# A change to a kernel

A Trainium2 kernel in raw Bass. Each change is traced through the code before it is run; then its result is given, and at the end why.

## The inputs

The reference program's inputs, by name, type and shape:

~~~text
L0_attn_a_x: float32 [8, 256, 128]
L0_attn_a_Mq: float32 [128, 512]
L0_attn_a_Mk: float32 [128, 512]
L0_attn_a_Mv: float32 [128, 128]
L0_attn_b_wq: float32 [128, 128]
L0_attn_b_w_down: float32 [128, 64]
L0_attn_b_wk_up: float32 [64, 128]
L0_attn_b_wv_up: float32 [64, 128]
L0_attn_b_wo: float32 [128, 128]
L0_ffn_w_gate: float32 [128, 8]
L0_ffn_b_gate: float32 [8]
L0_ffn_W1: float32 [8, 128, 512]
L0_ffn_b1: float32 [8, 512]
L0_ffn_W2: float32 [8, 512, 128]
L0_ffn_b2: float32 [8, 128]
~~~

## The kernel

This version passes the check below. Parts that the changes do not touch are left out, as marked.

~~~python
from contextlib import ExitStack
import numpy as np
import concourse.bass as bass
from concourse import mybir
ALU = mybir.AluOpType
ACT = mybir.ActivationFunctionType
AX = mybir.AxisListType
F32 = mybir.dt.float32
BF16 = mybir.dt.bfloat16
I32 = mybir.dt.int32
U32 = mybir.dt.uint32
P = 128
D = 128
B = 8
T = 256
NT = B * T // P
# ... lines 17 to 20 left out
RT = T // HA
SCALE_A = 1.0 / 8.0
NE = 8
MLP = 512
MC = MLP // P
# ... lines 26 to 31 stand in the diff
PAGE = 32
NPG = T // PAGE
SCALE_B = float(1.0 / np.sqrt(np.float32(DB)))
MASKED = -1e30
class Chain:
    def __init__(self, eng, sem):
        self.eng, self.sem, self.base, self.k = eng, sem, 0, 0
    def inc(self, ins):
        ins.then_inc(self.sem, 1)
        self.k += 1
    def wait(self):
        self.eng.wait_ge(self.sem, self.base + self.k)
# ... lines 44 to 48 left out
def build(nc, x_in, Mq_in, Mk_in, Mv_in, wq_in, wdown_in, wkup_in, wvup_in, wo_in,
          wg_in, bg_in, W1_in, b1_in, W2_in, b2_in, cst_in, sel_in, out, xs_dram):
    with ExitStack() as ctx:
        def sb(name, shape, dt=F32):
            return ctx.enter_context(nc.sbuf_tensor(name, shape, dt))
# ... lines 54 to 60 stand in the diff
        def const(name):
            a, b = CST[name]
            return cst[:, a:b]
        ident = const("ident")
# ... lines 65 to 71 left out
        xb = sb("xb", [D, 2, T])
# ... lines 73 to 76 left out
        E = sb("E", [P, 4, 2, 2, T])
# ... lines 78 to 88 left out
        zeros = sb("zeros", [P, D])
        lg = sb("lg", [P, 2, NE])
        lmax = sb("lmax", [P, 2])
        lsub = sb("lsub", [P, NT, NE])
        lexp = sb("lexp", [P, NT, NE])
        route_p = sb("route_p", [P, 2, NT])
# ... lines 95 to 99 left out
        above = sb("above", [P, NE, NT])
        tiles = sb("tiles", [P, 4, NE])
        place = sb("place", [P, 2, NE])
        mine = sb("mine", [P, 2, NE])
        pos_f = sb("pos_f", [P, 2])
        pos = sb("pos", [P, NT], U32)
        posb = sb("posb", [P, 2, 2], U32)
        past = sb("past", [P, SLOTS, NE])
        expert_f = sb("expert_f", [P, SLOTS])
        expert = sb("expert", [P, SLOTS], I32)
        skip = sb("skip", [P, NE])
# ... lines 111 to 122 stand in the diff
        wdown = sb("wdown", [D, LAT])
# ... lines 124 to 132 stand in the diff
        Vb = sb("Vb", [P, 2, 2, HB, 32])
        nm = sb("nm", [P, 2, HB])
        nmr = sb("nmr", [P, 2, HB])
        ms = sb("ms", [P, 2, P], BF16)
        mT = sb("mT", [P, 2, P], BF16)
        rsum = sb("rsum", [P, 2, HB])
        OTb = vs[:, :, :, :, :].rearrange("p s h c n -> p (s h c n)").rearrange(
            "p (a q t) -> p a q t", a=2, t=T)
        spare = OT[:, :, :, :, :].rearrange("p h j s i -> p (h j s i)").rearrange("p (k u c) -> p k u c", k=2, u=2)
        att, attT = spare[:, 0, :, :], spare[:, 1, :, :]
        qT = QT[:, :, :, :].rearrange("p a j t -> p (a j t)").bitcast(BF16).rearrange(
            "p (a n t) -> p a n t", a=2, t=T)
        kT = keys[:, :].bitcast(BF16).rearrange("p (a n h t) -> p a n h t", a=2, h=2, t=T)
        Eb = E[:, :, :, :, :].rearrange("p s h c q -> p (s h c q)")[:, 0:2 * 3 * 512].rearrange(
            "p (a k c) -> p a k c", a=2, c=512)
        pb = [ctx.enter_context(nc.psum_tensor(f"bank{i}", [P, 512], F32)) for i in range(4)]
        S4 = ctx.enter_context(nc.psum_tensor("S4", [P, 4, 512], F32))
        S = [S4[:, 0:2, :], S4[:, 2:4, :]]
        loaded = sem("loaded")
        x_loaded = [sem(f"x_loaded{g}") for g in range(4)]
        stored = sem("stored")
        norm = []
        for n in range(4):
            norm.append({k: sem(f"n{n}_{k}") for k in
                         ("stats", "go", "mv", "vareps", "rstd", "xn", "xt", "xnT")})
        a_xb = sem("a_xb")
        a_proj = sem("a_proj")
        a_evd = sem("a_evd")
        a_eva = sem("a_eva")
        a_scores = sem("a_scores")
        a_max = sem("a_max")
        a_exp = sem("a_exp")
        a_rden = sem("a_rden")
        a_vs = sem("a_vs")
        a_av = sem("a_av")
        a_ot = sem("a_ot")
        a_f = sem("a_f")
        a_x = sem("a_x")
        ffn = []
        for n in range(2):
            ffn.append({k: sem(f"f{n}_{k}") for k in
                        ("logits", "chain", "chain1", "chain2", "exp", "counts", "rank", "totals", "pos", "go",
                         "table", "scat0", "scat1",
                         "in0", "in1", "xt", "xgT", "h", "hb", "ht", "hT", "y", "yo",
                         "out0", "out1", "x")})
        gathered = [sem(f"gathered{c}") for c in range(B)]
        bs = {k: sem(f"b_{k}") for k in
              ("const", "chain0", "zero", "xb", "p1", "latT", "turnq", "p2", "turnk", "v", "vb", "chain", "split", "rep", "tq", "qT", "tk",
               "kT", "kTa", "s", "max", "mchain", "ms", "mt", "mT", "st", "exp", "pv", "ot", "on", "rsum", "att",
               "at", "attT", "y", "x")}
        b_loaded = sem("b_loaded")
        sel_loaded = sem("sel_loaded")
# ... lines 185 to 193 stand in the diff
                copies.append((t[:, :, u, :, 48:64], mask))
        copies.append((identb[:, :], ident))
# ... lines 196 to 201 stand in the diff
        def waits(eng, s, value):
            if not isinstance(value, int) or value > 0:
                eng.wait_ge(s, value)
        def live(tile):
            return not isinstance(tile, int) or 0 <= tile < SLOTS
        def there(b):
            return not isinstance(b, int) or 0 <= b < B
        def b_rounds(eng, round_):
# ... lines 210 to 214 left out
            for b in range(5, B + 1):
# ... lines 216 to 219 left out
        def b_parts(eng, chain, p, k):
# ... lines 221 to 225 left out
            if k == 0:
                flat = [turn[:, j, :, :, :].rearrange("p i u c -> p (i u c)") for j in range(2)]
                chain.inc(eng.tensor_tensor(rest[:, :, :, :].rearrange("p i u c -> p (i u c)"), flat[0], flat[1], ALU.add))
            for i in range(2):
                if k == 0:
                    chain.inc(eng.tensor_tensor(part(i, 0), view(turn[:, 0, :, :, :], i), view(turn[:, 1, :, :, :], i),
                                                ALU.add))
                elif k == 1:
                    chain.inc(eng.tensor_tensor(part(i, 1), view(rest, i), part(i, 0), ALU.subtract))
                    chain.inc(eng.tensor_tensor(view(rest2, i), view(rest, i), part(i, 0), ALU.subtract))
                else:
                    chain.inc(eng.tensor_tensor(part(i, 2), view(rest2, i), part(i, 1), ALU.subtract))
            chain.wait()
# ... lines 239 to 253 stand in the diff
        def _(sp):
            for g in range(4):
                sp.dma_start(x[:, 4 * g:4 * g + 4, :], x_view[:, 4 * g:4 * g + 4, :]).then_inc(x_loaded[g], 16)
            sp.dma_start(cst[:, :], cst_in).then_inc(loaded, 16)
# ... lines 258 to 264 stand in the diff
            sp.dma_start(wkv[:, D:2 * D], wvup_in).then_inc(b_loaded, 16)
            sp.dma_start(wo[:, :], wo_in).then_inc(b_loaded, 16)
            sp.dma_start(wg[:, :], wg_in).then_inc(w_loaded, 16)
            sp.dma_start(bg[:, :], bg_in.unsqueeze(0).to_broadcast([P, NE])).then_inc(w_loaded, 16)
            sp.dma_start(W1[:, :, :], W1_in.rearrange("e d m -> d e m")).then_inc(w_loaded, 16)
# ... lines 270 to 278 stand in the diff
                sp.wait_ge(f["scat1"], 16 * NT // 2)
# ... lines 280 to 295 stand in the diff
            sp.wait_ge(stored, 16 * B)
        def evacuate_a(eng, p, i, bank):
            copy = eng.tensor_copy if eng.engine == mybir.EngineType.DVE else eng.copy
            j0 = 4 * bank
# ... lines 300 to 311 left out
        def _(dve):
            def norm_stats(n, c, p):
                s = norm[n]
                for u in range(2):
                    dve.bn_stats(stat[:, p, u, :], x[:, bass.ds(c * 2 + u, 1), :].squeeze(1)).then_inc(s["stats"], 1)
                dve.wait_ge(s["stats"], c * 2 + 2)
                dve.sem_inc(s["go"], 1)
# ... lines 319 to 321 left out
            def norm_apply(n, c, p):
                s = norm[n]
                dve.wait_ge(s["rstd"], c + 1)
                if own(n, c):
                    if n == 1:
                        dve.wait_ge(copied, len(copies))
                elif isinstance(c, int) and c < 2:
                    if n > 0:
                        dve.wait_ge(norm[n - 1]["xt"], B)
                        if n == 2:
                            dve.wait_ge(ffn[0][f"scat{p}"], 16 * (NT // 2 - 2))
                else:
                    dve.wait_ge(s["xt"], c - 1)
                    if n % 2:
                        dve.wait_ge(ffn[n // 2][f"scat{p}"], (c - p) * 16)
# ... lines 337 to 342 stand in the diff
                chain = Chain(dve, f["chain1"])
                chain.restart(c * 7)
                dve.wait_ge(f["logits"], c + 1)
                chain.link(dve.tensor_tensor(lg[:, :, :], bank[:, 0:2 * NE].rearrange("p (t e) -> p t e", e=NE),
                                             bg[:, :].unsqueeze(1).to_broadcast([P, 2, NE]), ALU.add))
                chain.link(dve.tensor_reduce(lmax[:, :], lg[:, :, :], AX.X, ALU.max))
                lmb = lmax[:, :].unsqueeze(2).to_broadcast([P, 2, NE])
                chain.inc(dve.tensor_tensor(lsub[:, bass.ds(c * 2, 2), :], lg[:, :, :], lmb, ALU.subtract))
                chain.link(dve.tensor_tensor(cand[:, :, :], lg[:, :, :], lmb, ALU.is_equal))
                chain.link(dve.tensor_tensor(cand[:, :, :], cand[:, :, :],
                                             const("order").unsqueeze(1).to_broadcast([P, 2, NE]), ALU.mult))
                chain.link(dve.tensor_reduce(cmax[:, :], cand[:, :, :], AX.X, ALU.max))
                chain.link(dve.tensor_tensor(onehot[:, :, :], cand[:, :, :],
                                             cmax[:, :].unsqueeze(2).to_broadcast([P, 2, NE]), ALU.is_equal))
                assert chain.k == 7
                dve.tensor_tensor(pair[:, :], onehot[:, 0, :], onehot[:, 1, :], ALU.add).then_inc(f["counts"], 1)
            def route_places(n, c, p, bank):
                f = ffn[n]
# ... lines 361 to 363 left out
                chain.link(dve.tensor_tensor(place[:, 0, :], bank[:, 2 * NE:3 * NE], const("region"), ALU.add))
                chain.link(dve.tensor_tensor(place[:, 1, :], place[:, 0, :], onehot[:, 0, :], ALU.add))
                chain.link(dve.tensor_tensor(mine[:, :, :], place[:, :, :], onehot[:, :, :], ALU.mult))
                chain.link(dve.tensor_reduce(pos_f[:, :], mine[:, :, :], AX.X, ALU.add))
                last = dve.tensor_copy(pos[:, bass.ds(c * 2, 2)], pos_f[:, :])
                if not own(2 * n + 1, c):
                    last = dve.tensor_copy(posb[:, p, :], pos_f[:, :])
                last.then_inc(f["pos"], 1)
# ... lines 372 to 377 left out
            def a_norm(c):
                if there(c): norm_apply(0, c, c % 2)
                if there(c + 1):
                    dve.wait_ge(x_loaded[(c + 1) // 2], 16)
# ... lines 382 to 387 stand in the diff
            dve.wait_ge(x_loaded[1], 16)
            norm_stats(0, 2, 0)
            norm_apply(0, 1, 1)
            def a_evacuate(b, p, i):
                dve.wait_ge(a_proj, b * 5 + 2 * i + 1)
                evacuate_a(dve, p, i, 0).then_inc(a_evd, 1)
            def a_step(b, hp, p, lag, nxt):
# ... lines 395 to 407 left out
                if isinstance(b, int) and 4 * b + hp + 2 < B:
                    if 4 * b + hp + 3 < B:
# ... lines 410 to 428 left out
            def a_add(b, bank=pb[3]):
                dve.wait_ge(a_f, b + 1)
                xs = x[:, bass.ds(b * 2, 2), :]
# ... lines 432 to 460 left out
            def ffn_table(n):
                f = ffn[n]
# ... lines 463 to 465 left out
                link(dve.tensor_tensor(above[:, :, :], pb[3][:, 3 * NE:4 * NE].unsqueeze(2).to_broadcast([P, NE, NT]),
                                       const("steps").unsqueeze(1).to_broadcast([P, NE, NT]), ALU.is_gt))
                link(dve.tensor_reduce(tiles[:, 0, :], above[:, :, :], AX.X, ALU.add))
                link(dve.tensor_tensor_scan(tiles[:, 1, :], const("ones")[:, 0:NE], tiles[:, 0, :], 0.0,
                                            ALU.mult, ALU.add))
                chain.inc(dve.tensor_tensor(past[:, :, :],
                                            const("slots").unsqueeze(2).to_broadcast([P, SLOTS, NE]),
                                            tiles[:, 1, :].unsqueeze(1).to_broadcast([P, SLOTS, NE]), ALU.is_ge))
                link(dve.tensor_scalar(skip[:, :], tiles[:, 0, :], -float(P), float(REGION), ALU.mult, ALU.add))
                chain.inc(dve.tensor_reduce(expert_f[:, :], past[:, :, :], AX.X, ALU.add))
                link(dve.tensor_tensor(skipped[:, :, 0:NE - 1], past[:, :, 0:NE - 1],
                                       skip[:, 0:NE - 1].unsqueeze(1).to_broadcast([P, SLOTS, NE - 1]), ALU.mult))
                chain.inc(dve.tensor_scalar(expert[:, :], expert_f[:, :], float(NE - 1), None, ALU.min))
                link(dve.tensor_reduce(row_f[:, :], skipped[:, :, 0:NE - 1], AX.X, ALU.add))
                dve.scalar_tensor_tensor(out=row[:, :], in0=const("slots"), scalar=float(P), in1=row_f[:, :],
                                         op0=ALU.mult, op1=ALU.add).then_inc(f["table"], 1)
            def ffn_weights(n):
                f = ffn[n]
                chain = Chain(dve, f["chain"])
                chain.restart(9)
                dve.wait_ge(f["exp"], 2)
                chain.link(dve.tensor_reduce(route_p[:, 1, :], lexp[:, :, :], AX.X, ALU.add))
                chain.link(dve.reciprocal(route_p[:, 0, :], route_p[:, 1, :]))
# ... lines 489 to 500 stand in the diff
                        waits(dve, f["ht"], s - 1)
                        dve.tensor_tensor(hb[:, par, :], S4[:, par, :], b1[:, bass.ds(e, 1), :].squeeze(1), ALU.add
                                          ).then_inc(f["hb"], 1)
                    if live(s - 2):
                        e2 = dve.value_load(expert[0:1, bass.ds(s - 2, 1)], min_val=0, max_val=NE - 1)
                        dve.wait_ge(f["y"], s - 1)
                        if isinstance(s, int):
                            waits(dve, f[f"out{par}"], 16 * ((s - 2) // 2))
                        else:
                            dve.wait_ge(f[f"out{par}"], (s - 2 - par) * 8)
                        dve.tensor_tensor(yo[:, par, :], pb[1 + par][:, 0:D], b2[:, bass.ds(e2, 1), :].squeeze(1),
                                          ALU.add).then_inc(f["yo"], 1)
# ... lines 513 to 521 stand in the diff
            ffn_table(0)
            ffn_weights(0)
            ffn_tiles(0)
            def b_turn(b, i, src, done):
                dve.wait_ge(bs["latT"] if i == 0 else bs["v"], b + 1)
                cos = const("cos").rearrange("p (u d) -> p u d", u=2)
                sin = const("sin").rearrange("p (u r) -> p u r", u=2)
                for u in range(2):
                    v = src(u).rearrange("p (h d) -> p h d", d=DB)
                    o = [turn[:, k, i, u, :].rearrange("p (h d) -> p h d", d=DB) for k in range(2)]
                    c = cos[:, u, :].unsqueeze(1).to_broadcast([P, HB, DB])
                    sn = sin[:, u, 0:DB].unsqueeze(1).to_broadcast([P, HB, DB])
# ... lines 534 to 541 left out
            def b_repeat(b, p):
                dve.wait_ge(bs["split"], b + 1)
                waits(dve, bs["tk"], b * 2 - 2)
                for t, hi, mid in ((qs, (0, 1), (2, 3)), (ks, (0, 2), (1, 3))):
                    v = t[:, p, :, :, :].rearrange("p u h c -> p (u h) c")
                    dst = v[:, :, 8 * hi[1]:8 * hi[1] + 32].rearrange("p n (m d) -> p n m d", d=8)[:, :, 0:4:3, :]
                    dve.tensor_copy(dst, v[:, :, 0:8].unsqueeze(2).to_broadcast([P, 2 * HB, 2, 8]))
                    last = dve.tensor_copy(v[:, :, 8 * mid[1]:8 * mid[1] + 8], v[:, :, 8 * mid[0]:8 * mid[0] + 8])
                last.then_inc(bs["rep"], 1)
            def b_max(b, q):
                if q == 0:
                    waits(dve, bs["ms"], b)
# ... lines 554 to 561 left out
            def b_normal(b, u):
# ... lines 563 to 566 left out
                waits(dve, bs["at"], b)
                dve.tensor_tensor(att[:, u, :].rearrange("p (h d) -> p h d", d=DB), o[:, :, 0:DB],
                                  rsum[:, u, :].unsqueeze(2).to_broadcast([P, HB, DB]), ALU.mult
# ... lines 570 to 578 left out
            def b_round(b, p):
# ... lines 580 to 614 left out
                if l:
                    dve.wait_ge(bs["at"], b)
# ... lines 617 to 640 left out
            for c in range(B + 1):
                if c < B:
                    ffn_add(0, c)
                    dve.wait_ge(ffn[0]["x"], 2 * c + 2)
# ... lines 645 to 654 left out
            dve.sem_inc(bs["split"], 1)
# ... lines 656 to 658 left out
            for h in range(B, B + 2):
                router_first(1, h)
                router_second(1, h)
            dve.wait_ge(ffn[1]["chain1"], 7 * B)
            dve.sem_inc(ffn[1]["exp"], 1)
            ffn_table(1)
            ffn_weights(1)
            ffn_tiles(1)
            for c in range(B):
                ffn_add(1, c)
        @block.scalar
        def _(act):
            def norm_out(n, c, p, bank):
                s = norm[n]
                act.wait_ge(s["xt"], c + 1)
# ... lines 674 to 679 left out
                act.copy(dst, bank[:, 0:T].rearrange("p (t c) -> p t c", t=2)).then_inc(s["xnT"], 1)
# ... lines 681 to 685 left out
            def a_step(b, hp, p, lag, nxt):
# ... lines 687 to 691 left out
                for h in range(2):
                    for c in range(2):
                        k = 2 * h + c
                        last = act.activation(E[:, hp, h, c, :], S[hp % 2][:, h, c * T:(c + 1) * T], ACT.Exp,
# ... lines 696 to 701 left out
                if isinstance(b, int) and 4 * b + hp + 2 < B:
                    norm_out(0, 4 * b + hp + 2, hp % 2, pb[3])
                if isinstance(b, int) and 4 * b + hp < len(copies):
                    if 4 * b + hp == 0:
                        act.wait_ge(loaded, 64)
                        act.wait_ge(sel_loaded, 16)
                    act.copy(*copies[4 * b + hp]).then_inc(copied, 1)
# ... lines 709 to 719 left out
                a_step(7, hp, 1, True, False)
            def ffn_exp(n):
                f = ffn[n]
                act.wait_ge(f["exp"], 1)
# ... lines 724 to 742 stand in the diff
            ffn_tiles(0)
            def b_latent(b):
                act.wait_ge(bs["p1"], b + 1)
                waits(act, bs["p2"], b)
                act.copy(latT[:, :], pb[0][0:LAT, T:2 * T]).then_inc(bs["latT"], 1)
            def b_v(b, p):
                act.wait_ge(bs["p2"], b + 1)
                src = pb[0][:, :].rearrange("p (u i h d) -> p u i h d", u=2, i=2, d=DB)
                waits(act, bs["vb"], b - 1)
# ... lines 752 to 760 left out
            def b_exp(b, q):
                act.wait_ge(bs["st"], b * 4 + q + 1)
                waits(act, bs["pv"], b * 4 + q - 1)
                act.activation(Eb[:, q % 2, :, :], S4[:, 0:3, :], ACT.Exp, scale=SCALE_B).then_inc(bs["exp"], 1)
            def b_outT(b, p, q):
                act.wait_ge(bs["pv"], b * 4 + q + 1)
                act.copy(OTb[:, p, q, :], pb[1][:, 0:T]).then_inc(bs["ot"], 1)
# ... lines 768 to 797 left out
            for c in range(B):
                norm_out(2, c, c % 2, pb[2 + c % 2])
                if c in (0, 2): b_latent(c // 2)
                if c in (1, 4): b_v(c // 3, c // 3)
            b_rounds(act, b_round)
            norm_out(3, B - 1, 1, pb[2])
            ffn_exp(1)
# ... lines 805 to 810 stand in the diff
            pool.memset(sofar[:, :], 0.0).then_inc(pool_const, 1)
            pool.memset(xnT[:, NT:NT + 2, :], 0.0).then_inc(pool_const, 1)
            pool.wait_ge(pool_const, 5)
            def inverse_deviation(n, c, p):
                s = norm[n]
                pool.wait_ge(s["mv"], c + 1)
                pool.tensor_tensor(rstd[:, p, :], mv[:, p, :, 1], consts[:, 0, :], ALU.add).then_inc(s["vareps"], 1)
                pool.wait_ge(s["vareps"], c + 1)
                pool.tensor_tensor(rstd[:, p, :], rstd[:, p, :], consts[:, 1, :], ALU.pow).then_inc(s["rstd"], 1)
            def scatter(n, c, p):
                f = ffn[n]
                pool.wait_ge(f["pos"], c + 1)
# ... lines 823 to 830 stand in the diff
            pool.memset(ms[:, :, :], 0.0).then_inc(bs["const"], 1)
            pool.wait_ge(bs["const"], 2)
            pool.memset(Vb[:, :, :, :, DB:DB + 1], 1.0).then_inc(bs["const"], 1)
            def a_stage(b, p):
                pool.tensor_tensor(xb[:, p, :].rearrange("p (u t) -> p u t", u=2), xnT[:, bass.ds(b * 2, 2), :],
                                   zeros[:, :].unsqueeze(1).to_broadcast([P, 2, P]), ALU.add).then_inc(a_xb, 1)
            def a_values(g, q, p, reuse):
# ... lines 838 to 840 left out
                v = Va[:, p, :, :].unsqueeze(1).to_broadcast([P, 2, 2, HA * VA])
                r = rden[:, q, :].rearrange("p (h c) -> p h c", h=2).unsqueeze(3).to_broadcast([P, 2, 2, HA * VA])
                pool.tensor_tensor(vs[:, q, :, :, :], v, r, ALU.mult).then_inc(a_vs, 1)
            def a_batch(b, p, lag, ahead):
                for hp in range(4):
# ... lines 846 to 852 left out
                    if isinstance(b, int) and 4 * b + hp + 3 < B:
                        inverse_deviation(0, 4 * b + hp + 3, (hp + 3) % 2)
                    a_values(b * 4 + hp, hp, p, lag)
                    if hp == 1 and there(b - 3):
                        scatter(0, b - 3, 1 - p)
                    if hp == 2 and there(b - 1):
# ... lines 859 to 865 stand in the diff
            a_batch(7, 1, True, False)
            scatter(0, 5, 1)
            inverse_deviation(1, 7, 1)
            scatter(0, 6, 0)
            scatter(0, 7, 1)
            pool.wait_ge(a_scores, 4 * B)
# ... lines 872 to 893 stand in the diff
            def b_split(b, p):
                chain = Chain(pool, bs["chain"])
                chain.restart((b - 1) * 9)
                pool.wait_ge(bs["turnq"], b + 1)
# ... lines 898 to 900 left out
                waits(pool, bs["tk"], b * 2 - 2)
# ... lines 902 to 904 left out
                pool.sem_inc(bs["split"], 1)
            def b_maxima(b):
# ... lines 907 to 909 left out
                waits(pool, bs["mt"], b)
                parts = ms[:, :, 0:3 * HB].rearrange("p u (h k) -> p u h k", k=3)
                chain.link(pool.tensor_tensor(
                    parts[:, :, :, 0], nm[:, :, :], zeros[:, 0:2 * HB].rearrange("p (u h) -> p u h", u=2), ALU.add))
# ... lines 914 to 916 left out
                pool.sem_inc(bs["ms"], 1)
            def b_place_v(b, p):
                pool.wait_ge(bs["v"], b + 1)
                waits(pool, bs["pv"], b * 4 - 4)
                z = zeros[:, :].rearrange("p (h d) -> p h d", d=DB)
# ... lines 922 to 925 left out
            def b_round(b, p):
                if isinstance(b, int) and b == 5:
                    for c in range(2):
                        inverse_deviation(3, c, c)
# ... lines 930 to 933 left out
                if isinstance(b, int) and b in (5, 6):
                    inverse_deviation(3, b - 3, (b - 3) % 2)
                if there(b + 4):
                    pool.wait_ge(bs["latT"], b + 3)
                    b_stage(b + 4, p)
# ... lines 939 to 944 stand in the diff
                    scatter(1, 1, 1)
                    inverse_deviation(3, 5, 1)
                    for c in (2, 3):
                        scatter(1, c, c % 2)
                    inverse_deviation(3, 6, 0)
                    scatter(1, 4, 0)
                if isinstance(b, int) and b == 8:
                    inverse_deviation(3, 7, 1)
                    scatter(1, 5, 1)
            pool.wait_ge(norm[2]["xnT"], B)
            pool.wait_ge(bs["latT"], 1)
            b_stage(2, 0)
# ... lines 957 to 965 stand in the diff
                s = norm[n]
                pe.wait_ge(s["xn"], c + 1)
                if n % 2 == 0 and not (n == 0 and c < 2):
                    waits(pe, s["xnT"], c - (0 if n == 0 else 1))
                for u in range(2):
                    last = pe.transpose(bank[:, u * P:(u + 1) * P], normed(n, c, p)[:, u, :], ident)
                last.then_inc(s["xt"], 1)
            def logits(n, c, p, bank):
# ... lines 974 to 976 left out
                last.then_inc(ffn[n]["logits"], 1)
            def ranks(n, c, bank):
                f = ffn[n]
                pe.wait_ge(f["counts"], c + 1)
                waits(pe, f["chain2"], c * 5)
                pe.matmul(bank[:, 2 * NE:3 * NE], const("ones"), sofar[:, :], start=True, stop=False)
                pe.matmul(bank[:, 2 * NE:3 * NE], const("before"), pair[:, :], start=False, stop=True
                          ).then_inc(f["rank"], 1)
            def totals(n):
                f = ffn[n]
                pe.wait_ge(f["chain2"], 5 * B)
                pe.matmul(pb[3][:, 3 * NE:4 * NE], const("ones"), sofar[:, :], start=True, stop=True
                          ).then_inc(f["totals"], 1)
            pe.wait_ge(loaded, 64)
# ... lines 991 to 1036 left out
            def a_step(b, hp, p, lag, nxt):
# ... lines 1038 to 1043 left out
                for c in range(2):
                    for h in range(2):
                        rows = slice(64 * h, 64 * h + 64)
                        last = pe.matmul(S[hp % 2][:, h, c * T:(c + 1) * T],
                                         KH[rows, p, hp, 4 * c:4 * c + 4, :],
                                         QT[rows, p, :, hp * RT:(hp + 1) * RT], start=True, stop=True)
# ... lines 1050 to 1057 left out
                if hp == 2 and lag:
                    if there(b - 3):
                        pe.wait_ge(ffn[0]["pos"], b - 2)
                    if isinstance(b, int) and b == 1:
                        pe.wait_ge(norm[0]["xnT"], B)
# ... lines 1063 to 1067 left out
                if isinstance(b, int) and 4 * b + hp + 2 < B:
                    norm_transpose(0, 4 * b + hp + 2, hp % 2, pb[3])
            pe.wait_ge(pool_const, 5)
# ... lines 1071 to 1091 left out
            pe.wait_ge(ffn[0]["pos"], 6)
# ... lines 1093 to 1096 left out
            pe.wait_ge(ffn[0]["pos"], 7)
            logits(0, 7, 1, pb[3])
            ranks(0, 7, pb[3])
            totals(0)
# ... lines 1101 to 1107 stand in the diff
                    if live(s):
                        e = pe.value_load(expert[0:1, bass.ds(s, 1)], min_val=0, max_val=NE - 1)
                    if live(s + 1):
                        if isinstance(s, int):
                            pe.wait_ge(f[f"in{1 - par}"], 16 * ((s + 1) // 2 + 1))
# ... lines 1113 to 1119 stand in the diff
                        pe.matmul(S4[:, par, :], xgT[:, par, :], W1[:, bass.ds(e, 1), :].squeeze(1), start=True, stop=True
                                  ).then_inc(f["h"], 1)
                    if live(s - 1):
                        pe.wait_ge(f["hb"], s)
                        waits(pe, f["hT"], s - 2)
                        for c in range(MC):
                            last = pe.transpose(S4[:, 3 - par, c * P:(c + 1) * P],
                                                hb[:, 1 - par, c * P:(c + 1) * P], ident)
                        last.then_inc(f["ht"], 1)
                    if live(s - 2):
                        pe.wait_ge(f["hT"], s - 1)
                        waits(pe, f["yo"], s - 3)
                        for c in range(MC):
                            last = pe.matmul(pb[1 + par][:, 0:D], hT[:, par, c, :],
                                             W2[:, bass.ds(e2, 1), c, :].squeeze(1), start=(c == 0), stop=(c == MC - 1))
                        last.then_inc(f["y"], 1)
                    return e, before
                slot_steps(pe, step, SLOTS + 1)
            ffn_tiles(0)
            def b_q(b, p):
# ... lines 1140 to 1145 left out
                pe.matmul(pb[0][0:LAT, T:2 * T], wdown[:, :], xb[:, p, :], start=True, stop=True).then_inc(bs["p1"], 1)
# ... lines 1147 to 1153 left out
            def b_transpose(src, p, i, done):
                dst = pb[0][:, :].bitcast(BF16)
                for n in range(4):
                    for u in range(2):
                        last = pe.transpose(dst[:, n * T + u * P:n * T + (u + 1) * P],
# ... lines 1159 to 1168 left out
            def b_scores(b, p, q):
# ... lines 1170 to 1173 left out
                for d in range(2):
                    n = 2 * q + d
                    waits(pe, bs["max"], before + d)
                    pe.matmul(pb[2 + d][:, :], qT[:, p, n, P:T], kT[:, p, n, :, :], start=True, stop=True
                              ).then_inc(bs["s"], 1)
                waits(pe, bs["max"], before + 2)
                for d in range(2):
                    n = 2 * q + d
                    last = pe.matmul(S4[:, 3, d * T:(d + 1) * T], qT[:, p, n, 0:P], kT[:, p, n, :, 0:P],
# ... lines 1183 to 1187 left out
            def b_scoresT(b, p, q):
                if q == 0:
                    pe.wait_ge(bs["mT"], b + 1)
                waits(pe, bs["exp"], b * 4 + q)
# ... lines 1192 to 1218 left out
            def b_round(b, p):
# ... lines 1220 to 1228 left out
                if l:
                    waits(pe, bs["x"], b - 1)
# ... lines 1231 to 1239 left out
                if n and router_at(b, 0) is not None:
                    pe.wait_ge(norm[3]["xnT"], router_at(b, 0))
                    waits(pe, ffn[1]["pos"], router_at(b, 0) - 1)
# ... lines 1243 to 1247 left out
                if c:
                    waits(pe, bs["att"], b * 2 - 1)
# ... lines 1250 to 1264 left out
                if l:
# ... lines 1266 to 1269 left out
                    last.then_inc(bs["at"], 1)
# ... lines 1271 to 1293 left out
            def router_first(h):
# ... lines 1295 to 1298 left out
                if h == 2:
                    pe.wait_ge(pool_const, 6)
                if there(h - 2):
                    waits(pe, ffn[1]["pos"], h - 2)
                    logits(1, h - 2, h % 2, pb[3])
                if there(h - 1):
                    waits(pe, norm[3]["xnT"], h - 1)
# ... lines 1306 to 1313 left out
            pe.wait_ge(bs["const"], 3)
            pe.wait_ge(copied, len(copies))
            pe.wait_ge(bs["zero"], 1)
            for c in range(B):
# ... lines 1318 to 1327 left out
            for h in range(B, B + 2):
# ... lines 1329 to 1331 left out
            ffn_tiles(1)
def _constants():
    i = np.arange(P)
    cols = {}
    cols["ident"] = np.eye(P)
    cols["pick"] = np.concatenate([np.eye(P) * ((i // VA) % 2 == jj)[:, None] for jj in range(2)], 1)
    inv = 1.0 / 10000.0 ** (np.arange(0, DB, 2, dtype=np.float32) / DB)
    ang = np.outer(np.arange(T, dtype=np.float32), inv)
    cos, sin = np.repeat(np.cos(ang), 2, 1), np.repeat(np.sin(ang), 2, 1)
    sin[:, 0::2] *= -1
    page = np.arange(T)[:, None] // PAGE
    pages = np.arange(NPG)[None, :]
    zero = np.zeros((T, 8))
    qmask = np.concatenate([np.where(page < pages, MASKED, 0.0), zero], 1)
    kmask = np.concatenate([page == pages, zero], 1)
    for name, c in (("cos", cos), ("sin", sin), ("qmask", qmask), ("kmask", kmask)):
        cols[name] = np.concatenate([c[:P], c[P:]], 1)
    cols["order"] = np.tile(NE - np.arange(NE), (P, 1))
# ... lines 1350 to 1355 stand in the diff
def _select():
    s = np.zeros((P, HB, P), np.float32)
    for h in range(HB):
        s[3 * h:3 * h + 3, h, :] = 1.0
    return s.reshape(P, HB * P)
# ... lines 1361 to 1367 left out
def kernel(**inputs):
# ... lines 1369 to 1371 left out
    arrays = {f"in_{n}": np.ascontiguousarray(inputs[n]) for n in _INS}
    arrays["in_constants"] = np.concatenate(list(_constants().values()), 1).astype(np.float32)
    arrays["in_select"] = _select()
    args = [nc.dram_tensor(n, a.shape, mybir.dt.from_np(a.dtype), kind="ExternalInput").ap()
            for n, a in arrays.items()]
    out = nc.dram_tensor("out_0", (B, T, D), F32, kind="ExternalOutput").ap()
    xs = nc.dram_tensor("slots", (ROWS, D), F32).ap()
# ... lines 1379 to 1381 left out
~~~

## The check

Each version is built for the chip and then run in the instruction-level simulator with its race detector on. The run must end, and the outputs must be finite and agree with the reference within bounds. A version can fail by a data race, a semaphore race, a deadlock, NaN or inf, wrong values, a read of memory that it has not written, or a refusal by the build. The simulator fills memory that was never written with NaN and refuses most reads of bytes that still belong to an earlier tile. The race detector takes semaphore waits and drains, with what follows from them, as order. Queue order serves between TensorE's matmuls and transposes, except in the row-tile case below; on another engine it does not order a compute instruction's write after an earlier compute instruction's read, whatever the distance. It also counts as data races, when nothing orders them, two engines on one PSUM bank and 32-partition quadrant, reads included; two matmuls from different row tiles of one tiling mode into one bank and quadrant; and two Pool instructions in which different Q7 cores both read or both write the same 16 partitions, the cores being counted from each operand's start partition. A wait on an engine's compute instruction covers its earlier compute instructions. Most reads of SBUF or PSUM bytes last written under another tensor's name are refused, padding included.

## Change 1, to the kernel above

~~~diff
--- before.py
+++ after.py
@@ -26,6 +26,10 @@
 SLOTS = NT + NE - 1
 REGION = NT * P
 ROWS = NE * REGION + (SLOTS - NT) * P
+W = D + 4
+REST = SLOTS - NT
+PADS = NE + REST
+TURN = 6
 HB = 16
 DB = D // HB
 LAT = 64
@@ -54,7 +58,7 @@
         def sem(name):
             return ctx.enter_context(nc.semaphore(name))
         x = sb("x", [P, NT, D])
-        xnb = sb("xnb", [P, 2, 2, D])
+        xnb = sb("xnb", [P, 2, 2, W])
         xnT = sb("xnT", [D, NT + 2, P])
         xnTb = sb("xnTb", [D, 2, 2, P])
         cst = sb("cst", [P, NCST])
@@ -111,12 +115,13 @@
         skipped = sb("skipped", [P, SLOTS, NE])
         row_f = sb("row_f", [P, SLOTS])
         row = sb("row", [P, SLOTS], I32)
-        xg = sb("xg", [P, 2, D])
+        xg = sb("xg", [P, 2, W])
+        token = sb("token", [P, TURN, 1], U32)
         xgT = sb("xgT", [D, 2, P])
         hb = sb("hb", [P, 2, MLP])
         hT = sb("hT", [P, 2, MC, P])
         yo = sb("yo", [P, 2, D])
-        yg = sb("yg", [P, NT, D])
+        yg = sb("yg", [P, NT, W])
         sel = sb("sel", [P, HB, P], BF16)
         identb = sb("identb", [P, P], BF16)
         wq = sb("wq", [D, HB * DB])
@@ -124,9 +129,11 @@
         wkv = sb("wkv", [LAT, 2 * D])
         wo = sb("wo", [D, D])
         latT = sb("latT", [LAT, T])
-        turn = sb("turn", [P, 2, 2, 2, D])
-        rest = sb("rest", [P, 2, 2, D])
-        rest2 = sb("rest2", [P, 2, 2, D])
+        ropes = sb("ropes", [P, 16 * D])
+        turn = ropes[:, 0:8 * D].rearrange("p (j i u d) -> p j i u d", j=2, i=2, u=2)
+        rest = ropes[:, 8 * D:12 * D].rearrange("p (i u d) -> p i u d", i=2, u=2)
+        rest2 = ropes[:, 12 * D:16 * D].rearrange("p (i u d) -> p i u d", i=2, u=2)
+        pad = ropes[:, 0:PADS * W].rearrange("p (k w) -> p k w", w=W)
         qs = sb("qs", [P, 2, 2, HB, 64], BF16)
         ks = sb("ks", [P, 2, 2, HB, 64], BF16)
         vst = sb("vst", [P, 2, 2, D])
@@ -185,9 +192,13 @@
         w_loaded = sem("w_loaded")
         pool_const = sem("pool_const")
         copied = sem("copied")
-        slots_zero = sem("slots_zero")
+        slots_zero = [sem(f"slots_zero{n}") for n in range(2)]
+        pads = sem("pads")
+        named = sem("named")
+        rows = [nc.dram_tensor(f"rows{n}", (ROWS, W), F32).ap() for n in range(2)]
+        y_dram = xs_dram
         block = ctx.enter_context(nc.Block())
-        copies = [(sel[:, 4 * k:4 * k + 4, :], yg[:, 4 * k:4 * k + 4, :]) for k in range(4)]
+        copies = [(sel[:, 4 * k:4 * k + 4, :], yg[:, 4 * k:4 * k + 4, 0:D]) for k in range(4)]
         for t, name in ((qs, "qmask"), (ks, "kmask")):
             for u in range(2):
                 mask = const(name)[:, 16 * u:16 * u + 16].unsqueeze(1).unsqueeze(1).to_broadcast([P, 2, HB, 16])
@@ -196,6 +207,10 @@
         def own(n, c):
             return n == 3 or (n == 1 and isinstance(c, int) and c >= B - 2)
         def normed(n, c, p):
+            if own(n, c):
+                return yg[:, 2 * c:2 * c + 2, 0:D]
+            return xnb[:, p, :, 0:D]
+        def rows_of(n, c, p):
             if own(n, c):
                 return yg[:, 2 * c:2 * c + 2, :]
             return xnb[:, p, :, :]
@@ -239,15 +254,15 @@
         def slot_steps(eng, step, last):
             held = None
             for s in range(-1, 3):
-                held = step(s, s % 2, held)
-            each = 6
+                held = step(s, s % TURN, held)
+            each = TURN
             with eng.Fori(0, (SLOTS - 5) // each) as k:
                 held = None
                 for i in range(each):
-                    held = step(k * each + (3 + i), (3 + i) % 2, held)
+                    held = step(k * each + (3 + i), (3 + i) % TURN, held)
             held = None
             for s in range(SLOTS - 2, last + 1):
-                held = step(s, s % 2, held)
+                held = step(s, s % TURN, held)
         x_view = x_in.rearrange("b (u p) d -> p (b u) d", p=P)
         out_view = out.rearrange("b (u p) d -> p (b u) d", p=P)
         @block.sync
@@ -258,7 +273,7 @@
             sp.dma_start(Mq[:, :], Mq_in).then_inc(loaded, 16)
             sp.dma_start(Mk[:, :], Mk_in).then_inc(loaded, 16)
             sp.dma_start(Mv[:, :], Mv_in).then_inc(loaded, 16)
-            sp.dma_start(yg[:, :, :], sel_in.rearrange("p (h k) -> p h k", h=HB)).then_inc(sel_loaded, 16)
+            sp.dma_start(yg[:, :, 0:D], sel_in.rearrange("p (h k) -> p h k", h=HB)).then_inc(sel_loaded, 16)
             sp.dma_start(wq[:, :], wq_in).then_inc(b_loaded, 16)
             sp.dma_start(wdown[:, :], wdown_in).then_inc(b_loaded, 16)
             sp.dma_start(wkv[:, 0:D], wkup_in).then_inc(b_loaded, 16)
@@ -270,9 +285,13 @@
             sp.dma_start(W2[:, :, :, :], W2_in.rearrange("e (c p) d -> p e c d", p=P)).then_inc(w_loaded, 16)
             sp.dma_start(b1[:, :, :], b1_in.unsqueeze(0).to_broadcast([P, NE, MLP])).then_inc(w_loaded, 16)
             sp.dma_start(b2[:, :, :], b2_in.unsqueeze(0).to_broadcast([P, NE, D])).then_inc(w_loaded, 16)
-            sp.wait_ge(pool_const, 1)
-            sp.dma_start(xs_dram.rearrange("(s p) d -> p s d", p=P),
-                         zeros[:, :].unsqueeze(1).to_broadcast([P, ROWS // P, D])).then_inc(slots_zero, 16)
+            sp.wait_ge(pads, 2)
+            for n in range(2):
+                tiles_of = rows[n].rearrange("(s p) w -> p s w", p=P)
+                for e in range(NE):
+                    sp.dma_start(tiles_of[:, e * NT:(e + 1) * NT, :],
+                                 pad[:, e, :].unsqueeze(1).to_broadcast([P, NT, W])).then_inc(slots_zero[n], 16)
+                sp.dma_start(tiles_of[:, NE * NT:NE * NT + REST, :], pad[:, NE:PADS, :]).then_inc(slots_zero[n], 16)
             def ffn_loads(n):
                 f = ffn[n]
                 sp.wait_ge(f["scat0"], 16 * NT // 2)
@@ -280,16 +299,25 @@
                 sp.wait_ge(f["table"], 1)
                 def load(s, par):
                     at = sp.value_load(row[0:1, bass.ds(s, 1)], min_val=0, max_val=ROWS - P)
-                    waits(sp, f["xt"], s - 1)
-                    sp.dma_start(xg[:, par, :], xs_dram[bass.ds(at, P), :]).then_inc(f[f"in{par}"], 16)
+                    waits(sp, f["xgT"], s - 1)
+                    sp.dma_start(xg[:, par, :], rows[n][bass.ds(at, P), :]).then_inc(f[f"in{par}"], 16)
                 load(0, 0)
                 load(1, 1)
                 with sp.Fori(1, SLOTS // 2) as k:
                     load(k * 2, 0)
                     load(k * 2 + 1, 1)
                 load(SLOTS - 1, 0)
-            ffn_loads(0)
-            ffn_loads(1)
+            def ffn_return(n):
+                f = ffn[n]
+                sp.wait_ge(f["out0"], 16 * ((SLOTS + 1) // 2))
+                sp.wait_ge(f["out1"], 16 * (SLOTS // 2))
+                for c in range(B):
+                    sp.dma_start(yg[:, 2 * c:2 * c + 2, 0:D],
+                                 y_dram[c * T:(c + 1) * T, :].rearrange("(u p) d -> p u d", p=P)
+                                 ).then_inc(gathered[c], 16)
+            for n in range(2):
+                ffn_loads(n)
+                ffn_return(n)
             for c in range(B):
                 sp.wait_ge(ffn[1]["x"], 2 * c + 2)
                 sp.dma_start(out_view[:, 2 * c:2 * c + 2, :], x[:, 2 * c:2 * c + 2, :]).then_inc(stored, 16)
@@ -337,6 +365,9 @@
                 for u in range(2):
                     last = dve.tensor_scalar(normed(n, c, p)[:, u, :], x[:, bass.ds(c * 2 + u, 1), :].squeeze(1),
                                              mv[:, p, u, 0:1], rstd[:, p, u:u + 1], ALU.subtract, ALU.mult)
+                if n == 1 and not own(n, c):
+                    last = dve.tensor_copy(xnb[:, p, :, D:D + 1].bitcast(U32),
+                                           const("tokens")[:, bass.ds(c * 2, 2)].unsqueeze(2))
                 last.then_inc(s["xn"], 1)
             def route_logits(n, c, p, bank):
                 f = ffn[n]
@@ -382,6 +413,10 @@
                     norm_stats(0, c + 1, (c + 1) % 2)
             dve.wait_ge(pool_const, 3)
             a_norm(-1)
+            dve.wait_ge(loaded, 64)
+            dve.wait_ge(pads, 1)
+            dve.tensor_copy(pad[:, :, D:D + 1].bitcast(U32), const("padding").unsqueeze(2)).then_inc(pads, 1)
+            dve.tensor_copy(yg[:, :, D:D + 1].bitcast(U32), const("tokens").unsqueeze(2)).then_inc(named, 1)
             dve.wait_ge(x_loaded[0], 16)
             norm_stats(0, 1, 1)
             norm_apply(0, 0, 0)
@@ -489,12 +524,14 @@
             def ffn_tiles(n):
                 f = ffn[n]
                 dve.wait_ge(f["table"], 1)
-                def step(s, par, held):
+                def step(s, turn_at, held):
                     if live(s):
                         e = dve.value_load(expert[0:1, bass.ds(s, 1)], min_val=0, max_val=NE - 1)
+                    par = turn_at % 2
                     if live(s + 1):
                         dve.wait_ge(f["xt"], s + 2)
                         waits(dve, f["h"], s)
+                        dve.tensor_copy(token[:, (turn_at + 1) % TURN, :], xg[:, 1 - par, D:D + 1].bitcast(U32))
                         dve.tensor_copy(xgT[:, 1 - par, :], pb[0][:, 0:P]).then_inc(f["xgT"], 1)
                     if live(s):
                         dve.wait_ge(f["h"], s + 1)
@@ -513,9 +550,9 @@
                 slot_steps(dve, step, SLOTS + 1)
             def ffn_add(n, c):
                 f = ffn[n]
-                dve.wait_ge(gathered[c], 32 * n + 32)
+                dve.wait_ge(gathered[c], 16 * n + 16)
                 for t in (2 * c, 2 * c + 1):
-                    dve.scalar_tensor_tensor(out=x[:, t, :], in0=yg[:, t, :], scalar=route_p[:, 0, t:t + 1],
+                    dve.scalar_tensor_tensor(out=x[:, t, :], in0=yg[:, t, 0:D], scalar=route_p[:, 0, t:t + 1],
                                              in1=x[:, t, :], op0=ALU.mult, op1=ALU.add).then_inc(f["x"], 1)
             dve.wait_ge(ffn[0]["chain1"], 7 * B)
             dve.sem_inc(ffn[0]["exp"], 1)
@@ -724,19 +761,14 @@
                 act.activation(lexp[:, :, :], lsub[:, :, :], ACT.Exp).then_inc(f["exp"], 1)
             def ffn_tiles(n):
                 f = ffn[n]
-                def step(s, par, held):
-                    if live(s - 3):
-                        at = act.value_load(row[0:1, bass.ds(s - 3, 1)], min_val=0, max_val=ROWS - P)
+                def step(s, turn_at, held):
+                    par = turn_at % 2
                     if live(s - 1):
                         act.wait_ge(f["ht"], s)
                         waits(act, f["y"], s - 2)
                         act.activation(hT[:, 1 - par, :, :], S4[:, 3 - par, :].rearrange("p (c t) -> p c t", c=MC),
                                        ACT.Relu).then_inc(f["hT"], 1)
-                    if live(s - 3):
-                        act.wait_ge(f["yo"], s - 2)
-                        act.dma_start(xs_dram[bass.ds(at, P), :], yo[:, 1 - par, :]
-                                      ).then_inc(f[f"out{1 - par}"], 16)
-                slot_steps(act, step, SLOTS + 2)
+                slot_steps(act, step, SLOTS)
             norm_out(1, 6, 0, pb[1])
             norm_out(1, 7, 1, pb[1])
             ffn_exp(0)
@@ -805,6 +837,7 @@
             ffn_tiles(1)
         @block.gpsimd
         def _(pool):
+            pool.memset(pad[:, :, :], 0.0).then_inc(pads, 1)
             pool.memset(zeros[:, :], 0.0).then_inc(pool_const, 1)
             pool.memset(consts[:, 0, :], EPS).then_inc(pool_const, 1)
             pool.memset(consts[:, 1, :], -0.5).then_inc(pool_const, 1)
@@ -823,8 +856,8 @@
                 pool.sem_inc(f["go"], 1)
                 for u in range(2):
                     place = pos[:, 2 * c + u:2 * c + u + 1] if own(2 * n + 1, c) else posb[:, p, u:u + 1]
-                    pool.indirect_dma_start(out=xs_dram, out_offset=bass.IndirectOffsetOnAxis(place, 0),
-                                            in_=normed(2 * n + 1, c, p)[:, u, :], in_offset=None).then_inc(f[f"scat{p}"], 16)
+                    pool.indirect_dma_start(out=rows[n], out_offset=bass.IndirectOffsetOnAxis(place, 0),
+                                            in_=rows_of(2 * n + 1, c, p)[:, u, :], in_offset=None).then_inc(f[f"scat{p}"], 16)
             for c in range(3):
                 inverse_deviation(0, c, c % 2)
             pool.memset(Vb[:, :, :, :, :], 0.0).then_inc(bs["const"], 1)
@@ -859,7 +892,7 @@
                         inverse_deviation(1, b - 1, 1 - p)
             for b in range(3):
                 a_batch(b, b % 2, b > 0, True)
-            pool.wait_ge(slots_zero, 16)
+            pool.wait_ge(slots_zero[0], 16 * (NE + 1))
             with pool.Fori(0, 2) as h:
                 a_batch(h * 2 + 3, 1, True, True)
                 a_batch(h * 2 + 4, 0, True, True)
@@ -872,22 +905,19 @@
             pool.memset(keys[:, :], 0.0).then_inc(bs["zero"], 1)
             pool.wait_ge(ffn[0]["totals"], 1)
             pool.memset(sofar[:, :], 0.0).then_inc(pool_const, 1)
-            def gather(n, c):
+            def ffn_tiles(n):
                 f = ffn[n]
-                for t in (2 * c, 2 * c + 1):
-                    pool.indirect_dma_start(out=yg[:, t, :], out_offset=None, in_=xs_dram,
-                                            in_offset=bass.IndirectOffsetOnAxis(pos[:, t:t + 1], 0)
-                                            ).then_inc(gathered[c], 16)
-            def all_out(n):
-                f = ffn[n]
-                pool.wait_ge(f["out0"], 16 * ((SLOTS + 1) // 2))
-                pool.wait_ge(f["out1"], 16 * (SLOTS // 2))
-            all_out(0)
-            for c in range(B + 1):
-                if c < B:
-                    gather(0, c)
-                if c > 0:
-                    inverse_deviation(2, c - 1, (c - 1) % 2)
+                def step(s, turn_at, held):
+                    if live(s):
+                        pool.wait_ge(f["yo"], s + 1)
+                        pool.sem_inc(f["go"], 1)
+                        pool.indirect_dma_start(out=y_dram, out_offset=bass.IndirectOffsetOnAxis(token[:, turn_at, :], 0),
+                                                in_=yo[:, turn_at % 2, :], in_offset=None
+                                                ).then_inc(f[f"out{turn_at % 2}"], 16)
+                slot_steps(pool, step, SLOTS - 1)
+            ffn_tiles(0)
+            for c in range(B):
+                inverse_deviation(2, c, c % 2)
             def b_stage(b, p):
                 pool.tensor_tensor(xb[:, p, :].rearrange("p (u t) -> p u t", u=2), xnT[:, bass.ds(b * 2, 2), :],
                                    zeros[:, :].unsqueeze(1).to_broadcast([P, 2, P]), ALU.add).then_inc(bs["xb"], 1)
@@ -939,6 +969,7 @@
                 if there(b + 1):
                     b_maxima(b + 1)
                 if isinstance(b, int) and b == 6:
+                    pool.wait_ge(slots_zero[1], 16 * (NE + 1))
                     scatter(1, 0, 0)
                 if isinstance(b, int) and b == 7:
                     inverse_deviation(3, 4, 0)
@@ -957,9 +988,7 @@
             b_rounds(pool, b_round)
             for c in (6, 7):
                 scatter(1, c, c % 2)
-            all_out(1)
-            for c in range(B):
-                gather(1, c)
+            ffn_tiles(1)
         @block.tensor
         def _(pe):
             def norm_transpose(n, c, p, bank):
@@ -1101,7 +1130,8 @@
             def ffn_tiles(n):
                 f = ffn[n]
                 pe.wait_ge(f["table"], 1)
-                def step(s, par, held):
+                def step(s, turn_at, held):
+                    par = turn_at % 2
                     e, before, e2 = None, *(held or (None, None))
                     if live(s - 2) and e2 is None:
                         e2 = pe.value_load(expert[0:1, bass.ds(s - 2, 1)], min_val=0, max_val=NE - 1)
@@ -1113,7 +1143,7 @@
                         else:
                             pe.wait_ge(f[f"in{1 - par}"], (s + 1 - (1 - par)) * 8 + 16)
                         waits(pe, f["xgT"], s + 1)
-                        pe.transpose(pb[0][:, 0:P], xg[:, 1 - par, :], ident).then_inc(f["xt"], 1)
+                        pe.transpose(pb[0][:, 0:P], xg[:, 1 - par, 0:D], ident).then_inc(f["xt"], 1)
                     if live(s):
                         pe.wait_ge(f["xgT"], s + 1)
                         waits(pe, f["hb"], s - 1)
@@ -1350,6 +1380,8 @@
     cols["region"] = np.tile(REGION * np.arange(NE), (P, 1))
     cols["steps"] = np.tile(P * np.arange(NT), (P, 1))
     cols["slots"] = np.tile(np.arange(SLOTS), (P, 1))
+    cols["tokens"] = P * np.arange(NT)[None, :] + np.arange(P)[:, None]
+    cols["padding"] = B * T + P * np.arange(PADS)[None, :] + np.arange(P)[:, None]
     cols["ones"] = np.ones((P, P))
     cols["before"] = np.triu(np.ones((P, P)), 1)
     return cols
~~~

### Trace

1. Hunks in diff order.
   - Constants `W = D + 4` = 132, `REST` = 23 − 16 = 7, `PADS` = 15, `TURN = 6`.
   - `xnb`, `xg` and `yg` widen from 128 to 132 columns. `token` [P, 6, 1] U32 is new.
   - `turn`, `rest` and `rest2` become views of `ropes` (2048 columns). `pad` aliases its columns 0 to 1979.
   - Semaphores: `slots_zero` becomes a pair; `pads` and `named` are new. DRAM: `rows[0]`, `rows[1]` of [17280, 132]; `y_dram` is `xs_dram`.
   - `normed` gives 128 columns and `rows_of` gives all 132. `slot_steps` passes `s % TURN`.
   - SP: fills both `rows` from `pad`, loads slots after `xgT`, and returns `yg` with plain DMAs.
   - DVE: token copies in `norm_apply`, into `pad`, into `yg`, and into `token`. ACT loses its slot stores.
   - Pool: memset of `pad`, scatter of `rows_of`, `ffn_tiles` with scatters to `y_dram`; the gathers go. PE: slices `xg`. Constants `tokens` and `padding` are added.

2. Space: `xnb` grows by 64 B, `xg` by 32, `token` by 24, `yg` by 256, constants by 31 × 4 = 124, about 500 B in all. `ropes` is 8192 B against 4096 + 2048 + 2048, the same. The total cannot be formed from the printed lines, and the growth is small.

3. Loop counts. `(SLOTS - 5) // each` = 18 // 6 = 3, so the loop covers s = 3 to 20, and the tail starts at 21. In the loop `(3 + i) % 6` matches s % 6, since k × 6 adds nothing; 21 % 6 = 3. Pool's `last` is 22, so it scatters slots 0 to 22. ACT's last is 23, where `live(s - 1)` is slot 22. The counts agree.

4. Is `token` overwritten while a scatter reads it? At DVE step s, entry (s+1) % 6 was last used by slot s−5. At step s−1 DVE waited on `out{par}` before writing `yo` for slot s−3, which covers the scatter of slot s−5. At s = 10 that is slot 5, and entry 11 % 6 = 5. This closes.

5. Is `xg` reloaded before DVE has read its token? The load of slot s waits `xgT` ≥ s−1, so slot s−2 is done. The token copy stands before the `xgT` increment on DVE, and a wait on an engine's compute instruction covers its earlier compute instructions. This closes.

6. Startup. `pool.memset(pad...)` takes `pads` to 1. DVE waits `pads` ≥ 1 and `loaded` ≥ 64, then takes it to 2. SP has already issued the four `loaded` DMAs before `sp.wait_ge(pads, 2)`. No cycle. Each `slots_zero[n]` gets 8 + 1 DMAs, 16 × 9 = 144, which is the value waited.

7. Who writes every byte that the router scatter reads? The scatter now takes `in_=rows_of(2 * n + 1, c, p)[:, u, :]`, which for c = 0 is `xnb[:, 0, u, :]`, columns 0 to 131.
   - `norm_apply` writes `normed(...)`, columns 0 to 127.
   - The added copy writes `xnb[:, p, :, D:D + 1]`, column 128.
   - Columns 129, 130 and 131 have no writer in the diff. Before it the tensor had only 128 columns. An unchanged line could reach them only through a full slice of `xnb`. The five `pool_const` increments awaited by `pool.wait_ge(pool_const, 5)` are `zeros`, two of `consts`, `sofar` and `xnT`, none of them `xnb`.
   So 12 bytes per partition row are read by the indirect DMA without having been written.

8. Does `yg` cover its own case, c = 6 and 7 for n = 1? `sel_in` goes to `yg[:, :, 0:D]`, and the `named` copy writes `yg[:, :, D:D + 1]`. Columns 129 to 131 are again unwritten, and `rows_of` returns the full width. By contrast `pad` is memset over all 132 columns, so the initial fill of `rows` is clean. The fault lies only in the scatter sources. The first is `scatter(0, 0, ...)`, reached at hp = 1 of batch 3 after `slots_zero[0]`.

9. What follows if that read were let through? NaN columns would go to `rows[0]` and into `xg[:, par, 129:132]`. PE reads `xg[:, 1 - par, 0:D]` and DVE reads only column D, so the NaN would not reach an output. The failure is the read of unwritten bytes itself.

10. The `ropes` alias. SP's DMAs for `rows[1]` read `pad`; their completion is `slots_zero[1]`. The only wait on it is Pool's, at `b == 6`. DVE's `b_turn` writes `turn`, columns 0 to 1023 of the same bytes, for batches well before that. Do the later SP loads that PE waits for order it? The Trainium skill's DMA page says completion is not FIFO per issuing engine, so `in0` says nothing about `slots_zero[1]`. Waiting on `slots_zero[0]` does not cover the second set either. The unchanged lines cannot name `slots_zero[1]`, so this is a write after an unordered read, a second fault, met after the first FFN.

11. Are the padding destinations unique? For a slot past the total, `row` is 7 × REGION + (s − sum of the first seven tile counts) × 128. With sum 17 and two tiles for expert 7, slots 19 to 22 read local tiles 2 to 5, all filled from `pad[:, 7, :]`. Their tokens are all 2048 + 896 + p. Slots 19 and 20 then scatter to the same `y_dram` rows, and only slots two apart are ordered through `out{par}`. This depends on the routing and is a possible third fault. The rows are never returned, so values are untouched.

12. Returning results. SP waits 16 × 12 on `out0` and 16 × 11 on `out1`, matching 12 even and 11 odd slots. Tokens 0 to 2047 are each written once, and `gathered[c]` rises by 16 per FFN, as `ffn_add` now expects. This part is sound.

13. Ranking. The read of columns 129 to 131 of `xnb` is certain on every schedule and comes in the first FFN's scatter, before `b_turn` touches `ropes` and before any slot is scattered to `y_dram`. The unordered reuse of `pad` would be next. The forecast is a refused read of never-written memory; the main doubt is whether the DMA's read of unused columns is checked, in which case the race over `ropes` would surface instead.

Verdict before the run: it reads memory that it has not written, or goes out of bounds (chance of passing: 7 in 100).

### Result

The version read memory that it had not written, or went out of bounds.

~~~text
RuntimeError: Attempt to read data for sbuf tensor xnb (id: 7) accessed memory that's partially uninitialized
~~~

## Trying a fix

Step 7 found it. The message names `xnb`: `rows_of` hands the scatter 132 columns (`W = D + 4`), while `norm_apply` writes 0 to 127 and the token copy 128. Step 8's `yg` has the same gap. Every row must be fully written; `W = D + 1` removes the three unused columns from both.

~~~diff
--- before.py
+++ after.py
@@ -27,5 +27,5 @@
 REGION = NT * P
 ROWS = NE * REGION + (SLOTS - NT) * P
-W = D + 4
+W = D + 1
 REST = SLOTS - NT
 PADS = NE + REST
~~~

With `W` at 129 the norm fills columns 0 to 127 and the token copies fill 128, in `xnb` and `yg` alike. `pad` takes 1935 of the 2048 columns of `ropes`, and every other buffer shrinks. The odd row width is a small risk at the build. What remains are the later doubts: reuse of `ropes` by `turn`, and unused slots of the last expert that scatter to equal padding rows; these weigh heavily. Chance of passing: 57 in 100.

The patched version failed with a data race.

~~~text
RaceCondition: Single-core race (core 0)
WRITE(slots) without proper synchronization with prior op WRITE(slots) that updates f0_out1 to 160, but this WRITE only waited on f0_out1 >= 144. Both are SDMA packets (numbered per (queue, engine) ring, over the whole run, in the order their producers registered them): prior is packet #35 on SWDGE queue 0 (qPoolDynamic) engine 0; current is packet #36 on SWDGE queue 0 (qPoolDynamic) engine 0: same ring (engine 0), but no packet from #35 up to (not including) #36 carries DMB or WB, and a bit on the later packet itself orders nothing before it. Remedy: DMB or WB on the earlier packet (or one be [cut]
[cut]
~~~

### A second try, on top of the first

The first fault is gone; one it hid shows. The prior write takes `f0_out1` to 160, the tenth odd slot, 19; the current write waited for 144, slot 17, so it is likely slot 20. Both are packets of engine 0's ring, #35 and #36; that ring does not order two writes. The message's end is cut. As step 11 argued, consecutive tiles of the last expert are all filled from `pad[:, 7, :]`, so the rows in them that no token took name equal `y_dram` rows. `yo`'s waits order only slots two apart. The fill DMA set this off. Neighbouring tiles need different tokens. The last expert owns tiles 112 to 134, and blocks 7 to 14 of `pad` are free for it. Cycling those eight keeps scatters independent, where a wait per slot would serialise them.

~~~diff
--- before.py
+++ after.py
@@ -289,8 +289,10 @@
             for n in range(2):
                 tiles_of = rows[n].rearrange("(s p) w -> p s w", p=P)
-                for e in range(NE):
+                for e in range(NE - 1):
                     sp.dma_start(tiles_of[:, e * NT:(e + 1) * NT, :],
                                  pad[:, e, :].unsqueeze(1).to_broadcast([P, NT, W])).then_inc(slots_zero[n], 16)
-                sp.dma_start(tiles_of[:, NE * NT:NE * NT + REST, :], pad[:, NE:PADS, :]).then_inc(slots_zero[n], 16)
+                for t in range((NE - 1) * NT, NE * NT + REST, REST + 1):
+                    m = min(REST + 1, NE * NT + REST - t)
+                    sp.dma_start(tiles_of[:, t:t + m, :], pad[:, NE - 1:NE - 1 + m, :]).then_inc(slots_zero[n], 16)
             def ffn_loads(n):
                 f = ffn[n]
@@ -560,4 +562,5 @@
             ffn_weights(0)
             ffn_tiles(0)
+            dve.wait_ge(slots_zero[1], 16 * (NE + 2))
             def b_turn(b, i, src, done):
                 dve.wait_ge(bs["latT"] if i == 0 else bs["v"], b + 1)
@@ -893,5 +896,5 @@
             for b in range(3):
                 a_batch(b, b % 2, b > 0, True)
-            pool.wait_ge(slots_zero[0], 16 * (NE + 1))
+            pool.wait_ge(slots_zero[0], 16 * (NE + 2))
             with pool.Fori(0, 2) as h:
                 a_batch(h * 2 + 3, 1, True, True)
@@ -970,5 +973,5 @@
                     b_maxima(b + 1)
                 if isinstance(b, int) and b == 6:
-                    pool.wait_ge(slots_zero[1], 16 * (NE + 1))
+                    pool.wait_ge(slots_zero[1], 16 * (NE + 2))
                     scatter(1, 0, 0)
                 if isinstance(b, int) and b == 7:
~~~

The fills start at tiles 112, 120 and 128 and take 8, 8 and 7 tiles, ending at 134; with seven other experts that is ten DMAs, so both Pool waits become 160. Any two scatters of adjacent slots now name disjoint rows, and slots two apart stay ordered by `out{par}`. The wait added on DVE orders `turn` directly after the reads of `pad`, step 10's doubt, and cannot deadlock. The left-out lines and the second FFN remain the risk. Chance of passing: 80 in 100.

The patched version passed the check.

The passing run confirms `W = D + 1` and the cycle of eight padding tiles together; it was not run on a chip. Both are cures. The DVE wait on `slots_zero[1]` adds order that `in0` already gave. The first forecast's "every other buffer shrinks" is false: only buffers declared with `W` do.

## Why change 1 failed

The check fails most reads of memory the kernel never wrote, this read of `xnb` included. Before the change `xnb` had 128 columns, and `tensor_scalar` through `normed` wrote all of them. The message does not say who reads; the first `scatter(0, 0, ...)` is the likely one, because the PE transposes read only `normed`. `W = D + 1` is a cure, since the unwritten bytes no longer exist.

The second fault rests on another rule: two of Pool's scatters that write the same bytes need a completion wait or an explicit drain of Pool between them, since a ring does not order a write after an earlier write. Before the change ACT stored each slot at its own `row`, so neighbouring slots never shared a destination.

By the code, a chip would take no harm from the first fault (not run). The stray columns would reach `rows[n]` and `xg`, but only `xg[:, 1 - par, 0:D]` and `xg[:, 1 - par, D:D + 1]` are read. The second touches only rows of `y_dram` from 2048 up, which `ffn_return` never reads.

The trace in hindsight. Step 7 decided the first result, and step 11 the run after the first try: its possible duplicate destinations were real.

Step 10 is false: "`in0` says nothing about `slots_zero[1]`". Fills and `xg` loads both span 128 partitions on SP's rings, so k = 16. The Trainium skill's DMA page says that when a later descriptor completes, earlier ones in its queue have finished reading. A full `in0` therefore covers the `pad` reads before `b_turn`. Step 13 repeats the error as "would be next"; what came next was step 11's collision.

The result settles the doubt about checking unused DMA columns.

To carry over. When a change widens a buffer's rows to carry an extra field and a DMA sends the whole row, check that every added column has a writer before the first send, spare columns included. When the field is a scatter's destination, check also that padding entries differ between scatters that no wait orders.
